# Two-layer graph message passing with encoder, layer normalisation and output projection

A Trainium2 kernel in raw Bass, and a series of changes to it. Each change is traced through the code, then its result is given.

The kernel encodes the node features, builds per-layer tables `a_table` and `b_table` in DRAM, the first layer's from 512-column wide chunks, and runs two message-passing layers and an output projection. In each layer the gpsimd engine gathers `a_table` rows by source index, the sync engine loads a 128-row `window` of `b_table`, and the tensor engine picks rows and sums messages with one-hot matrices while the scalar and vector engines copy, apply the ReLU and accumulate. Groups of 512 edges rotate through 8 slots of `src_ix`, `rows` and `window`, and through 2 copies of `onehot`, `spread`, `pre` and `msg`; node updates run in 256-column chunks beside later blocks and after the edges. If a flag computed on the chip finds that some group does not fit its window or starts below its `floor`, `all_windows` replaces `few_windows`. The engines are ordered by semaphores alone, and the ring semaphores are first raised by `SLOTS` so that the first waits pass.

## The inputs

The reference program's inputs, by name, type and shape:

~~~text
x: float32 [6250, 128]
src: int32 [206250]
dst: int32 [206250]
L0_gnn_W_enc: float32 [128, 128]
L0_gnn_b_enc: float32 [128]
L0_gnn_Wm1: float32 [2, 128, 256]
L0_gnn_bm1: float32 [2, 128]
L0_gnn_Wm2: float32 [2, 128, 128]
L0_gnn_bm2: float32 [2, 128]
L0_gnn_Wu: float32 [2, 128, 256]
L0_gnn_bu: float32 [2, 128]
L0_gnn_gamma: float32 [2, 128]
L0_gnn_beta: float32 [2, 128]
L0_gnn_W_out: float32 [128, 128]
L0_gnn_b_out: float32 [128]
~~~

## The kernel

This version passes the check below.

~~~python
import numpy as np
FEAT = 128
TILE = 128
TPG = 4
GROUP = TILE * TPG
WIN = 128
CHUNK = 256
WIDE = 512
SLOTS = 8
HALF = SLOTS // 2
BLOCK = 2 * SLOTS
LEAD = 2
LAYERS = 2
EPS = 1e-5
NO_NODE = 1 << 20
def sizes(nodes, edges):
    groups = -(-edges // GROUP)
    npad = -(-nodes // WIN) * WIN
    chunks = -(-npad // CHUNK)
    blocks = (groups - 1) // BLOCK
    beside = max(0, min(blocks - LEAD, chunks - 1))
    tail = int(beside == blocks - LEAD and 0 < beside < chunks - 1)
    return groups, npad, -(-groups // 128), chunks, -(-npad // WIDE), blocks, beside, tail
def build(nc, d, nodes, edges):
    import concourse.bass as bass
    from concourse import mybir
    from contextlib import ExitStack
    fp32, bf16, i32 = mybir.dt.float32, mybir.dt.bfloat16, mybir.dt.int32
    ALU, ACT = mybir.AluOpType, mybir.ActivationFunctionType
    AX = mybir.AxisListType
    GROUPS, NPAD, PER_ROW, CHUNKS, WIDES, BLOCKS, BESIDE, TAIL = sizes(nodes, edges)
    WINDOWS = NPAD // WIN
    PARTS = 3
    TOP = NPAD - WIN
    ctx = ExitStack()
    with ctx:
        def sb(name, shape, dt=fp32):
            return ctx.enter_context(nc.sbuf_tensor(name, shape, dt))
        def sem(name):
            return ctx.enter_context(nc.semaphore(name))
        a_table = [nc.dram_tensor(f"a_table{l}", (NPAD, FEAT), fp32, kind="Internal").ap() for l in range(LAYERS)]
        b_table = [nc.dram_tensor(f"b_table{l}", (NPAD, PARTS * FEAT), bf16, kind="Internal").ap() for l in range(LAYERS)]
        base_dram = nc.dram_tensor("base_dram", (128, PER_ROW), fp32, kind="Internal").ap()
        xT = sb("xT", [FEAT, NPAD])
        hT = sb("hT", [FEAT, NPAD])
        acc = sb("acc", [FEAT, NPAD])
        degree = sb("degree", [1, NPAD])
        dst_i = sb("dst_i", [TILE, GROUPS * TPG], i32)
        dst_f = sb("dst_f", [TILE, GROUPS * TPG])
        rel = sb("rel", [TILE, GROUPS * TPG])
        base_all = sb("base_all", [128, 128 * PER_ROW])
        base_row = sb("base_row", [1, 128 * PER_ROW], i32)
        w_enc = sb("w_enc", [FEAT, FEAT])
        w_out = sb("w_out", [FEAT, FEAT])
        w_m1 = sb("w_m1", [FEAT, LAYERS, 2 * FEAT])
        w_m2 = sb("w_m2", [FEAT, LAYERS, FEAT])
        w_uh = sb("w_uh", [FEAT, LAYERS, FEAT])
        w_ua = sb("w_ua", [FEAT, LAYERS, FEAT])
        cols = sb("cols", [FEAT, 2 + 3 * LAYERS])
        bm2_row = sb("bm2_row", [1, LAYERS, FEAT])
        bm1_all = sb("bm1_all", [128, LAYERS, FEAT])
        iota_i = sb("iota_i", [128, 128], i32)
        part_i = sb("part_i", [128, 1], i32)
        win_i = sb("win_i", [128, WINDOWS], i32)
        iota = sb("iota", [128, 128])
        part = sb("part", [128, 1])
        win_start = sb("win_start", [128, WINDOWS])
        ident = sb("ident", [128, 128])
        ones_col = sb("ones_col", [128, 1])
        averager = sb("averager", [128, 128])
        eps_col = sb("eps_col", [128, 1])
        zeros = sb("zeros", [FEAT, CHUNK])
        gmin = sb("gmin", [128, PER_ROW])
        gmax = sb("gmax", [128, PER_ROW])
        base = sb("base", [128, PER_ROW])
        spans = sb("spans", [128, PER_ROW])
        floor = sb("floor", [128, PER_ROW])
        unfit = sb("unfit", [128, 2, PER_ROW])
        unfit_any = sb("unfit_any", [128, 1])
        flag = sb("flag", [1, 1], i32)
        src_ix = sb("src_ix", [TILE, SLOTS, TPG], i32)
        rows = sb("rows", [TILE, SLOTS, GROUP])
        window = sb("window", [WIN, SLOTS, PARTS * FEAT], bf16)
        onehot = sb("onehot", [TILE, 2, GROUP])
        spread = sb("spread", [WIN, 2, GROUP], bf16)
        pre = sb("pre", [TILE, 2, GROUP])
        msg = sb("msg", [TILE, 2, GROUP])
        rel_win = sb("rel_win", [TILE, TPG])
        h_new = sb("h_new", [FEAT, 2, WIDE])
        a_stage = sb("a_stage", [128, 2, WIDE // 128, FEAT])
        b_stage = sb("b_stage", [128, 2, WIDE // 128, PARTS, FEAT], bf16)
        b_full = sb("b_full", [128, 2, WIDE // 128, FEAT])
        b_rest = sb("b_rest", [128, 2, WIDE // 128, FEAT])
        agg_s = sb("agg_s", [FEAT, CHUNK])
        u_s = sb("u_s", [FEAT, CHUNK])
        dev = sb("dev", [FEAT, CHUNK])
        sq = sb("sq", [FEAT, CHUNK])
        std = sb("std", [FEAT, CHUNK])
        rstd = sb("rstd", [FEAT, CHUNK])
        y_out = sb("y_out", [FEAT, CHUNK])
        RUN = PER_ROW * GROUP
        assert 2 * RUN <= SLOTS * GROUP
        flat_rows = rows[:, :, :].rearrange("p s e -> p (s e)")
        dst_g = flat_rows[:, 0:RUN].bitcast(i32)
        dst_gf = flat_rows[:, RUN:2 * RUN]
        dst_gv = flat_rows[:, 0:RUN]
        ps = ctx.enter_context(nc.psum_tensor("ps", [128, 8, 512], fp32))
        flipped, picked, summed_ps = ps[:, 0:2, :], ps[:, 2:4, :], ps[:, 4:6, :]
        by_part = lambda bank: ps[:, bank, :].rearrange("p (k f) -> p k f", f=FEAT)
        enc_ps = [ps[:, q, :] for q in range(2)]
        a0_ps, b0_ps = [by_part(2), by_part(3)], [by_part(4), by_part(5)]
        agg_ps, upd_ps, mean_ps, var_ps = (ps[:, 6 + k % 2, 0:CHUNK] for k in range(4))
        a1_ps, b1_ps = by_part(6), by_part(7)
        inputs_in = sem("inputs_in")
        x_in = sem("x_in")
        dst_in = sem("dst_in")
        iotas_made = sem("iotas_made")
        consts_made = sem("consts_made")
        cleared = sem("cleared")
        dve_step = sem("dve_step")
        unfit_found = sem("unfit_found")
        unfit_counted = sem("unfit_counted")
        flag_ready = sem("flag_ready")
        base_found = sem("base_found")
        base_stored = sem("base_stored")
        base_spread = sem("base_spread")
        rows_of_base = sem("rows_of_base")
        rel_ready = sem("rel_ready")
        enc_ready = sem("enc_ready")
        agg_ready = sem("agg_ready")
        agg_copied = sem("agg_copied")
        upd_ready = sem("upd_ready")
        u_ready = sem("u_ready")
        mean_ready = sem("mean_ready")
        dev_ready = sem("dev_ready")
        sq_ready = sem("sq_ready")
        var_ready = sem("var_ready")
        std_ready = sem("std_ready")
        rstd_ready = sem("rstd_ready")
        norm_ready = sem("norm_ready")
        h_ready = sem("h_ready")
        h_kept = sem("h_kept")
        table_ready = sem("table_ready")
        a_staged = sem("a_staged")
        b_full_ready = sem("b_full_ready")
        b_hi_ready = sem("b_hi_ready")
        b_rest_ready = sem("b_rest_ready")
        b_mid_ready = sem("b_mid_ready")
        b_staged = sem("b_staged")
        a0_stored = [sem(f"a0_stored{q}") for q in range(2)]
        b0_stored = [sem(f"b0_stored{q}") for q in range(2)]
        a1_stored = sem("a1_stored")
        b1_stored = sem("b1_stored")
        acc_cleared = sem("acc_cleared")
        proj_ready = sem("proj_ready")
        out_ready = sem("out_ready")
        y_stored = sem("y_stored")
        src_ready = [sem(f"src_ready{k}") for k in range(2)]
        rows_ready = [sem(f"rows_ready{k}") for k in range(SLOTS)]
        window_ready = [sem(f"window_ready{k}") for k in range(SLOTS)]
        onehot_ready = sem("onehot_ready")
        flipped_ready = sem("flipped_ready")
        spread_ready = sem("spread_ready")
        picked_ready = sem("picked_ready")
        pre_ready = sem("pre_ready")
        msg_ready = sem("msg_ready")
        summed_ready = sem("summed_ready")
        added = sem("added")
        edges_done = sem("edges_done")
        g_src_ready = sem("g_src_ready")
        g_rows_ready = sem("g_rows_ready")
        g_window_ready = sem("g_window_ready")
        g_rel_ready = sem("g_rel_ready")
        g_onehot_ready = sem("g_onehot_ready")
        g_flipped_ready = sem("g_flipped_ready")
        g_spread_ready = sem("g_spread_ready")
        g_picked_ready = sem("g_picked_ready")
        g_pre_ready = sem("g_pre_ready")
        g_msg_ready = sem("g_msg_ready")
        g_summed_ready = sem("g_summed_ready")
        g_added = sem("g_added")
        WEIGHTS = ("w_enc", "w_m1", "cols", "w_out", "w_m2", "w_uh", "w_ua", "bm2_row", "floor")
        LOADS = 16 * (len(WEIGHTS) + 1)
        block = ctx.enter_context(nc.Block())
        def in_wides(eng, body):
            pairs = max(1, (WIDES - 2) // 2)
            for c in range(min(2, WIDES)):
                body(c, c, 0, width(c))
            if pairs > 1:
                with eng.Fori(1, pairs) as i:
                    for q in range(2):
                        body(i * 2 + q, q, i, WIDE)
            for c in range(2 * pairs, WIDES):
                body(c, c % 2, c // 2, width(c))
        def width(c):
            return NPAD - c * WIDE if isinstance(c, int) and c == WIDES - 1 else WIDE
        def is_last_wide(c):
            return isinstance(c, int) and c == WIDES - 1
        def early(c):
            return isinstance(c, int) and c < 2
        def in_blocks(eng, body):
            plain = min(LEAD, BLOCKS)
            if plain:
                with eng.Fori(0, plain) as b:
                    body(b, BLOCK, None)
            if BESIDE:
                with eng.Fori(LEAD, LEAD + BESIDE) as b:
                    body(b, BLOCK, b - LEAD)
            for b in range(plain + BESIDE, BLOCKS):
                body(b, BLOCK, None)
            body(BLOCKS, GROUPS - BLOCKS * BLOCK, BESIDE if TAIL else None)
        def steps_beside(i, n):
            return range(i * BLOCK // n, (i + 1) * BLOCK // n)
        def in_rest(eng, first, step, layer):
            def body(c, w):
                for k in range(BLOCK):
                    step(layer, c, k, w)
            if CHUNKS - 1 > first:
                with eng.Fori(first, CHUNKS - 1) as c:
                    body(c, CHUNK)
            body(CHUNKS - 1, NPAD - (CHUNKS - 1) * CHUNK)
        def is_last(b, i):
            return isinstance(b, int) and b * BLOCK + i == GROUPS - 1
        def fills(layer, b, i):
            return b * (BLOCK // SLOTS) + i // SLOTS + 1 + layer * -(-(GROUPS - i % SLOTS) // SLOTS)
        def half_fills(layer, b, i):
            first = i % SLOTS // HALF * HALF
            return b * (BLOCK // SLOTS) + i // SLOTS + 1 + layer * -(-(GROUPS - first) // SLOTS)
        def load_starts(engine, b, i, n):
            _, starts = nc.values_load_multi_w_load_instructions(
                base_row[0:1, bass.ds(b * BLOCK + i, min(SLOTS, n - i))], engines=[engine], min_val=0, max_val=TOP,
                skip_runtime_bounds_check_because="the starts were clamped to 0..TOP where they were found")
            return starts
        def chunk(buf, c, w):
            return buf[:, bass.ds(c * CHUNK, w)]
        def wide(buf, c, w):
            return buf[:, bass.ds(c * WIDE, w)]
        def norms(layer, c, again):
            return c if layer == 0 else CHUNKS + c * 2 + again
        def by_node(table, start, w):
            return table[bass.ds(start, w), :].rearrange("(k p) f -> p k f", p=128)
        def a_rows(q, w):
            return a_stage[:, q, 0:w // 128, :]
        def b_rows(q, w):
            return b_stage[:, q, 0:w // 128, :, :].rearrange("p k t f -> p k (t f)")
        @block.sync
        def _(sp):
            sp.dma_start(dst_g, d["dst_groups"]).then_inc(dst_in, 16)
            sp.dma_start(xT[:, :], d["xT"]).then_inc(x_in, 16)
            for name, buf in zip(WEIGHTS, (w_enc, w_m1, cols, w_out, w_m2, w_uh, w_ua, bm2_row, floor)):
                view = buf[:, :, :] if len(buf.shape) == 3 else buf[:, :]
                sp.dma_start(view, d[name]).then_inc(inputs_in, 16)
            sp.dma_start(bm1_all[:, :, :], d["bm1"].rearrange("(o l) f -> o l f", o=1).broadcast_to([128, LAYERS, FEAT])
                         ).then_inc(inputs_in, 16)
            sp.dma_start(dst_i[:, :], d["dst_tiles"]).then_inc(dst_in, 16)
            sp.wait_ge(base_found, 1)
            sp.dma_start(base_dram, base[:, :]).then_inc(base_stored, 16)
            sp.wait_ge(base_stored, 16)
            sp.dma_start(base_all[:, :], base_dram.rearrange("(o p) k -> o (p k)", o=1).broadcast_to([128, 128 * PER_ROW])
                         ).then_inc(base_spread, 16)
            def store_tables(c, q, r, w):
                sp.wait_ge(a_staged, c + 1)
                sp.nop(nofuse=True)
                sp.dma_start(by_node(a_table[0], c * WIDE, w), a_rows(q, w)).then_inc(a0_stored[q], 16)
                if not early(c) or c == 1:
                    store_b(c - 1, 1 - q, WIDE)
            def store_b(c, q, w):
                sp.wait_ge(b_staged, c + 1)
                sp.nop(nofuse=True)
                sp.dma_start(by_node(b_table[0], c * WIDE, w), b_rows(q, w)).then_inc(b0_stored[q], 16)
            in_wides(sp, store_tables)
            store_b(WIDES - 1, (WIDES - 1) % 2, width(WIDES - 1))
            def few_windows(layer):
                def body(b, n, c):
                    for i in range(n):
                        g, slot = b * BLOCK + i + layer * GROUPS, i % SLOTS
                        if slot == 0:
                            starts = load_starts(mybir.EngineType.SP, b, i, n)
                        if slot % HALF == 0:
                            m = min(HALF, n - i)
                            sp.wait_ge(pre_ready, g + m)
                            sp.nop(nofuse=True)
                            sp.dma_start(src_ix[:, slot:slot + m, :].rearrange("p s t -> p (s t)"),
                                         d["src_tiles"][:, bass.ds((b * BLOCK + i) * TPG, m * TPG)]
                                         ).then_inc(src_ready[slot // HALF], 16)
                        if i == 0:
                            for q in range(2) if layer == 0 else ():
                                sp.wait_ge(b0_stored[q], 16 * ((WIDES + 1 - q) // 2))
                            if layer:
                                sp.wait_ge(b1_stored, CHUNKS * 16)
                        sp.wait_ge(picked_ready, g + 1)
                        sp.dma_start(window[:, slot, :], b_table[layer][bass.ds(starts[slot], WIN), :]
                                     ).then_inc(window_ready[slot], 16)
                if layer:
                    sp.wait_ge(pre_ready, layer * GROUPS + SLOTS)
                in_blocks(sp, body)
            def all_windows(layer):
                for q in range(2) if layer == 0 else ():
                    sp.wait_ge(b0_stored[q], 16 * ((WIDES + 1 - q) // 2))
                if layer:
                    sp.wait_ge(b1_stored, CHUNKS * 16)
                with sp.Fori(0, GROUPS) as g:
                    n = g + layer * GROUPS
                    sp.wait_ge(g_added, n * WINDOWS + 1)
                    sp.nop(nofuse=True)
                    sp.dma_start(src_ix[:, 0, :], d["src_tiles"][:, bass.ds(g * TPG, TPG)]).then_inc(g_src_ready, 16)
                    with sp.Fori(0, WINDOWS) as w:
                        sp.wait_ge(g_added, n * WINDOWS + w + 1)
                        sp.nop(nofuse=True)
                        sp.dma_start(window[:, 0, :], b_table[layer][bass.ds(w * WIN, WIN), :]).then_inc(g_window_ready, 16)
            sp.wait_ge(flag_ready, 1)
            many = sp.value_load(flag[0:1, 0:1], min_val=0, max_val=1)
            sp.wait_ge(rows_of_base, 1)
            for layer in range(LAYERS):
                with sp.If(many == 0):
                    few_windows(layer)
                with sp.Else():
                    all_windows(layer)
            sp.wait_ge(y_stored, CHUNKS * 16)
        @block.gpsimd
        def _(pool):
            pool.iota(iota_i[:, :], pattern=[[1, 128]], base=0, channel_multiplier=0).then_inc(iotas_made, 1)
            pool.iota(part_i[:, :], pattern=[[0, 1]], base=0, channel_multiplier=1).then_inc(iotas_made, 1)
            pool.iota(win_i[:, :], pattern=[[WIN, WINDOWS]], base=0, channel_multiplier=0).then_inc(iotas_made, 1)
            pool.memset(acc[:, :], 0.0).then_inc(cleared, 1)
            pool.memset(degree[:, :], 0.0).then_inc(cleared, 1)
            pool.wait_ge(flag_ready, 1)
            many = pool.value_load(flag[0:1, 0:1], min_val=0, max_val=1)
            def gather(layer, slot, t, done):
                pool.indirect_dma_start(
                    out=rows[:, slot, t * FEAT:(t + 1) * FEAT], out_offset=None, in_=a_table[layer][:, :],
                    in_offset=bass.IndirectOffsetOnAxis(ap=src_ix[:, slot, t:t + 1], axis=0)).then_inc(done, 16)
            def few_windows(layer):
                def body(b, n, c):
                    for i in range(n):
                        slot = i % SLOTS
                        if slot % HALF == 0:
                            pool.wait_ge(src_ready[slot // HALF], half_fills(layer, b, i) * 16)
                            pool.nop(nofuse=True)
                        pool.wait_ge(pre_ready, b * BLOCK + i + layer * GROUPS + 1)
                        pool.nop(nofuse=True)
                        for t in range(TPG):
                            gather(layer, slot, t, rows_ready[slot])
                in_blocks(pool, body)
            def all_windows(layer):
                with pool.Fori(0, GROUPS) as g:
                    pool.wait_ge(g_src_ready, (g + layer * GROUPS + 1) * 16)
                    pool.nop(nofuse=True)
                    for t in range(TPG):
                        gather(layer, 0, t, g_rows_ready)
            for layer in range(LAYERS):
                if layer:
                    pool.wait_ge(a1_stored, CHUNKS * 16)
                else:
                    for q in range(2):
                        pool.wait_ge(a0_stored[q], 16 * ((WIDES + 1 - q) // 2))
                        pool.nop(nofuse=True)
                    pool.wait_ge(unfit_found, 1)
                pool.nop(nofuse=True)
                with pool.If(many == 0):
                    few_windows(layer)
                with pool.Else():
                    all_windows(layer)
        @block.tensor
        def _(pe):
            def tables(layer, h, w, a_out, b_out):
                for out, of in ((a_out, 0), (b_out, FEAT)):
                    for k in range(w // 128):
                        last = nc.tensor.matmul(out[:, k, :], h[:, k * 128:(k + 1) * 128],
                                                w_m1[:, layer, of:of + FEAT], start=True, stop=True)
                last.then_inc(table_ready, 1)
            pe.wait_ge(consts_made, 1)
            pe.wait_ge(unfit_found, 1)
            nc.tensor.matmul(ps[0:1, 7, 0:1], unfit_any[:, :], ones_col[:, :], start=True, stop=True).then_inc(unfit_counted, 1)
            def encode(c, q, w):
                nc.tensor.matmul(enc_ps[q][:, 0:w], w_enc[:, :], wide(xT, c, w), start=True, stop=True).then_inc(enc_ready, 1)
            def stage0(c, q, r, w):
                if not is_last_wide(c):
                    encode(c + 1, 1 - q, width(c + 1))
                pe.wait_ge(h_ready, c + 1)
                if not early(c):
                    pe.wait_ge(a_staged, c - 1)
                    pe.wait_ge(b_full_ready, c - 1)
                tables(0, h_new[:, q, :], w, a0_ps[q], b0_ps[q])
            pe.wait_ge(inputs_in, LOADS)
            pe.wait_ge(x_in, 16)
            encode(0, 0, width(0))
            in_wides(pe, stage0)
            pe.wait_ge(flag_ready, 1)
            many = pe.value_load(flag[0:1, 0:1], min_val=0, max_val=1)
            pe.wait_ge(b_staged, WIDES)
            pe.wait_ge(a_staged, WIDES)
            def mean(m, w):
                pe.wait_ge(u_ready, m + 1)
                nc.tensor.matmul(mean_ps[:, 0:w], averager[:, :], u_s[:, 0:w], start=True, stop=True).then_inc(mean_ready, 1)
            def var(m, w):
                pe.wait_ge(sq_ready, m + 1)
                nc.tensor.matmul(var_ps[:, 0:w], averager[:, :], sq[:, 0:w], start=True, stop=True).then_inc(var_ready, 1)
            def step(layer, c, k, w):
                n = c + layer * CHUNKS
                if k == 0:
                    if layer == 0:
                        pe.wait_ge(b_staged, n + WIDES)
                    else:
                        pe.wait_ge(std_ready, norms(layer, c, 0))
                    nc.tensor.matmul(agg_ps[:, 0:w], w_m2[:, layer, :], chunk(acc, c, w), start=True, stop=False)
                    nc.tensor.matmul(agg_ps[:, 0:w], bm2_row[:, layer, :], chunk(degree, c, w), start=False, stop=True
                                     ).then_inc(agg_ready, 1)
                    nc.tensor.matmul(upd_ps[:, 0:w], w_uh[:, layer, :], chunk(hT, c, w), start=True, stop=False)
                elif k == 1:
                    pe.wait_ge(agg_copied, n + 1)
                    nc.tensor.matmul(upd_ps[:, 0:w], w_ua[:, layer, :], agg_s[:, 0:w], start=False, stop=True
                                     ).then_inc(upd_ready, 1)
                elif k == 2:
                    mean(norms(layer, c, 0), w)
                elif k == 3:
                    var(norms(layer, c, 0), w)
                elif k == 5:
                    pe.wait_ge(h_ready, n + WIDES + 1)
                    if layer == 0:
                        tables(1, h_new[:, 0, :], w, a1_ps, b1_ps)
                    else:
                        nc.tensor.matmul(agg_ps[:, 0:w], w_out[:, :], h_new[:, 0, 0:w], start=True, stop=True
                                         ).then_inc(proj_ready, 1)
                elif k == 6 and layer == 1:
                    mean(norms(layer, c, 1), w)
                elif k == 7 and layer == 1:
                    var(norms(layer, c, 1), w)
            def flip(q, done):
                for t in range(TPG):
                    at = slice(t * 128, (t + 1) * 128)
                    last = nc.tensor.transpose(flipped[:, q, at], onehot[:, q, at], ident[:, :])
                last.then_inc(done, 1)
            def pick(slot, q, done):
                for t in range(TPG):
                    at = slice(t * 128, (t + 1) * 128)
                    for p in range(PARTS):
                        last = nc.tensor.matmul(picked[:, q, at], spread[:, q, at],
                                                window[:, slot, p * FEAT:(p + 1) * FEAT],
                                                start=(p == 0), stop=(p == PARTS - 1))
                last.then_inc(done, 1)
            def count_edges(layer, q):
                for t in range(TPG if layer == 0 else 0):
                    at = slice(t * 128, (t + 1) * 128)
                    nc.tensor.matmul(summed_ps[0:1, q, WIN:2 * WIN], ones_col[:, :], onehot[:, q, at],
                                     start=(t == 0), stop=(t == TPG - 1))
            def sum_up(q, done):
                for t in range(TPG):
                    at = slice(t * 128, (t + 1) * 128)
                    last = nc.tensor.matmul(summed_ps[:, q, 0:WIN], msg[:, q, at], onehot[:, q, at],
                                            start=(t == 0), stop=(t == TPG - 1))
                last.then_inc(done, 1)
            def few_windows(layer):
                def flip_group(g, q):
                    pe.wait_ge(onehot_ready, g + SLOTS + 1)
                    pe.wait_ge(spread_ready, g + SLOTS - 1)
                    flip(q, flipped_ready)
                def body(b, n, c):
                    for i in range(n):
                        g, q = b * BLOCK + i + layer * GROUPS, i % 2
                        pe.wait_ge(spread_ready, g + SLOTS + 1)
                        pe.wait_ge(window_ready[i % SLOTS], fills(layer, b, i) * 16)
                        pe.wait_ge(pre_ready, g + SLOTS - 1)
                        pick(i % SLOTS, q, picked_ready)
                        if not is_last(b, i):
                            flip_group(g + 1, 1 - q)
                        if c is not None:
                            if i == 0:
                                pe.wait_ge(added, g + SLOTS)
                            for k in steps_beside(i, n):
                                step(layer, c, k, CHUNK)
                        pe.wait_ge(added, g + SLOTS - 1)
                        count_edges(layer, q)
                        pe.wait_ge(msg_ready, g + SLOTS + 1)
                        sum_up(q, summed_ready)
                flip_group(layer * GROUPS, 0)
                in_blocks(pe, body)
                pe.wait_ge(edges_done, layer + 1)
                in_rest(pe, BESIDE + TAIL, step, layer)
            def all_windows(layer):
                with pe.Fori(0, GROUPS) as g:
                    with pe.Fori(0, WINDOWS) as w:
                        n = (g + layer * GROUPS) * WINDOWS + w
                        pe.wait_ge(g_onehot_ready, n + 1)
                        flip(0, g_flipped_ready)
                        pe.wait_ge(g_spread_ready, n + 1)
                        pe.wait_ge(g_window_ready, n * 16 + 16)
                        pick(0, 0, g_picked_ready)
                        pe.wait_ge(g_msg_ready, n + 1)
                        count_edges(layer, 0)
                        sum_up(0, g_summed_ready)
                pe.wait_ge(edges_done, layer + 1)
                in_rest(pe, 0, step, layer)
            for layer in range(LAYERS):
                with pe.If(many == 0):
                    few_windows(layer)
                with pe.Else():
                    all_windows(layer)
        @block.scalar
        def _(act):
            def copy_a(n, q, w, a_out):
                act.wait_ge(table_ready, n + 1)
                nc.scalar.activation(a_rows(q, w), a_out[:, 0:w // 128, :], ACT.Copy).then_inc(a_staged, 1)
            def b_hi(n, q, w):
                act.wait_ge(b_full_ready, n + 1)
                nc.scalar.activation(b_stage[:, q, 0:w // 128, 0, :], b_full[:, q, 0:w // 128, :], ACT.Copy).then_inc(b_hi_ready, 1)
            def b_mid(n, q, w):
                act.wait_ge(b_rest_ready, n + 1)
                nc.scalar.activation(b_stage[:, q, 0:w // 128, 1, :], b_rest[:, q, 0:w // 128, :], ACT.Copy).then_inc(b_mid_ready, 1)
            def encoded(c, q, w):
                act.wait_ge(enc_ready, c + 1)
                if not early(c):
                    act.wait_ge(h_kept, c - 1)
                nc.scalar.activation(h_new[:, q, 0:w], enc_ps[q][:, 0:w], ACT.Identity, bias=cols[:, 0:1]).then_inc(h_ready, 1)
            def stage0(c, q, r, w):
                if not is_last_wide(c):
                    encoded(c + 1, 1 - q, width(c + 1))
                if not early(c):
                    act.wait_ge(a0_stored[q], r * 16)
                copy_a(c, q, w, a0_ps[q])
                if not early(c) or c == 1:
                    b_mid(c - 1, 1 - q, WIDE)
                if not early(c):
                    act.wait_ge(b0_stored[q], r * 16)
                b_hi(c, q, w)
            act.wait_ge(inputs_in, LOADS)
            encoded(0, 0, width(0))
            in_wides(act, stage0)
            b_mid(WIDES - 1, (WIDES - 1) % 2, width(WIDES - 1))
            act.wait_ge(flag_ready, 1)
            many = act.value_load(flag[0:1, 0:1], min_val=0, max_val=1)
            for q in range(2):
                act.wait_ge(a0_stored[q], 16 * ((WIDES + 1 - q) // 2))
                act.wait_ge(b0_stored[q], 16 * ((WIDES + 1 - q) // 2))
            def square(m, w):
                act.wait_ge(dev_ready, m + 1)
                nc.scalar.activation(sq[:, 0:w], dev[:, 0:w], ACT.Square).then_inc(sq_ready, 1)
            def root(m, w):
                act.wait_ge(var_ready, m + 1)
                nc.scalar.activation(std[:, 0:w], var_ps[:, 0:w], ACT.Sqrt, bias=eps_col[:, :]).then_inc(std_ready, 1)
            def step(layer, c, k, w):
                n = c + layer * CHUNKS
                if k == 0:
                    act.wait_ge(agg_ready, n + 1)
                    nc.scalar.activation(agg_s[:, 0:w], agg_ps[:, 0:w], ACT.Copy).then_inc(agg_copied, 1)
                elif k == 2:
                    square(norms(layer, c, 0), w)
                elif k == 3:
                    root(norms(layer, c, 0), w)
                elif k == 5 and layer == 0:
                    copy_a(n + WIDES, 0, w, a1_ps)
                    act.wait_ge(a_staged, n + WIDES + 1)
                    act.dma_start(by_node(a_table[1], c * CHUNK, w), a_rows(0, w)).then_inc(a1_stored, 16)
                elif k == 6 and layer == 0:
                    b_hi(n + WIDES, 0, w)
                    nc.scalar.activation(chunk(hT, c, w), h_new[:, 0, 0:w], ACT.Copy).then_inc(h_kept, 1)
                elif k == 7 and layer == 0:
                    b_mid(n + WIDES, 0, w)
                elif k == 9 and layer == 0:
                    act.wait_ge(b_staged, n + WIDES + 1)
                    act.dma_start(by_node(b_table[1], c * CHUNK, w), b_rows(0, w)).then_inc(b1_stored, 16)
                elif k == 12 and layer == 0:
                    act.wait_ge(a1_stored, (c + 1) * 16)
                    act.wait_ge(b1_stored, (c + 1) * 16)
                elif k == 6:
                    square(norms(layer, c, 1), w)
                elif k == 7:
                    root(norms(layer, c, 1), w)
                elif k == 9:
                    act.wait_ge(out_ready, c + 1)
                    act.dma_start(d["yT"][:, bass.ds(c * CHUNK, w)], y_out[:, 0:w]).then_inc(y_stored, 16)
                elif k == 12:
                    act.wait_ge(y_stored, (c + 1) * 16)
            def few_windows(layer):
                def spread_group(g, q):
                    act.wait_ge(flipped_ready, g + SLOTS + 1)
                    act.wait_ge(picked_ready, g + SLOTS - 1)
                    nc.scalar.activation(spread[:, q, :], flipped[:, q, :], ACT.Copy).then_inc(spread_ready, 1)
                def body(b, n, c):
                    for i in range(n):
                        g, q = b * BLOCK + i + layer * GROUPS, i % 2
                        act.wait_ge(pre_ready, g + SLOTS + 1)
                        act.wait_ge(summed_ready, g + SLOTS - 1)
                        nc.scalar.activation(msg[:, q, :], pre[:, q, :], ACT.Relu).then_inc(msg_ready, 1)
                        if not is_last(b, i):
                            spread_group(g + 1, 1 - q)
                        if c is not None:
                            for k in steps_beside(i, n):
                                step(layer, c, k, CHUNK)
                spread_group(layer * GROUPS, 0)
                in_blocks(act, body)
                in_rest(act, BESIDE + TAIL, step, layer)
            def all_windows(layer):
                with act.Fori(0, GROUPS) as g:
                    with act.Fori(0, WINDOWS) as w:
                        n = (g + layer * GROUPS) * WINDOWS + w
                        act.wait_ge(g_flipped_ready, n + 1)
                        nc.scalar.activation(spread[:, 0, :], flipped[:, 0, :], ACT.Copy).then_inc(g_spread_ready, 1)
                        act.wait_ge(g_pre_ready, n + 1)
                        nc.scalar.activation(msg[:, 0, :], pre[:, 0, :], ACT.Relu).then_inc(g_msg_ready, 1)
                in_rest(act, 0, step, layer)
            for layer in range(LAYERS):
                with act.If(many == 0):
                    few_windows(layer)
                with act.Else():
                    all_windows(layer)
        @block.vector
        def _(dve):
            steps = [0]
            def link(ins):
                steps[0] += 1
                ins.then_inc(dve_step, 1)
                dve.wait_ge(dve_step, steps[0])
            for ring in (onehot_ready, flipped_ready, spread_ready, picked_ready, pre_ready, msg_ready,
                         summed_ready, added):
                dve.sem_inc(ring, SLOTS)
            dve.sem_inc(g_added, 1)
            nc.vector.memset(ones_col[:, :], 1.0)
            nc.vector.memset(averager[:, :], 1.0 / FEAT)
            nc.vector.memset(eps_col[:, :], EPS)
            nc.vector.memset(zeros[:, :], 0.0)
            dve.wait_ge(iotas_made, 3)
            nc.vector.tensor_copy(iota[:, :], iota_i[:, :])
            nc.vector.tensor_copy(win_start[:, :], win_i[:, :])
            link(nc.vector.tensor_copy(part[:, :], part_i[:, :]))
            nc.vector.tensor_scalar(ident[:, :], iota[:, :], part[:, 0:1], None, ALU.is_equal).then_inc(consts_made, 1)
            dve.wait_ge(dst_in, 16 * 2)
            link(nc.vector.tensor_copy(dst_gf, dst_g))
            by_group = lambda buf: buf.rearrange("p (k e) -> p k e", e=GROUP)
            nc.vector.tensor_reduce(gmin[:, :], by_group(dst_gf), AX.X, ALU.min)
            link(nc.vector.scalar_tensor_tensor(dst_gv, dst_gf, float(NO_NODE), dst_gf, ALU.is_lt, ALU.mult))
            nc.vector.tensor_reduce(gmax[:, :], by_group(dst_gv), AX.X, ALU.max)
            nc.vector.tensor_scalar(base[:, :], gmin[:, :], float(TOP), 0.0, ALU.min, ALU.max).then_inc(base_found, 1)
            dve.wait_ge(base_found, 1)
            dve.wait_ge(inputs_in, LOADS)
            nc.vector.tensor_tensor(unfit[:, 1, :], floor[:, :], base[:, :], ALU.is_gt)
            link(nc.vector.tensor_tensor(spans[:, :], gmax[:, :], base[:, :], ALU.subtract))
            link(nc.vector.tensor_scalar(unfit[:, 0, :], spans[:, :], float(WIN), None, ALU.is_ge))
            nc.vector.tensor_reduce(unfit_any[:, :], unfit[:, :, :], AX.XY, ALU.max).then_inc(unfit_found, 1)
            dve.wait_ge(unfit_counted, 1)
            nc.vector.tensor_scalar(flag[:, :], ps[0:1, 7, 0:1], 0.0, None, ALU.is_gt).then_inc(flag_ready, 1)
            def b_full_step(stage, n, q, w, b_out):
                dve.wait_ge(table_ready, n + 1)
                nc.vector.tensor_tensor(b_full[:, q, 0:w // 128, :], b_out[:, 0:w // 128, :],
                                        bm1_all[:, stage:stage + 1, :].broadcast_to([128, w // 128, FEAT]),
                                        ALU.add).then_inc(b_full_ready, 1)
            def b_rest_step(n, q, w):
                dve.wait_ge(b_hi_ready, n + 1)
                nc.vector.tensor_tensor(b_rest[:, q, 0:w // 128, :], b_full[:, q, 0:w // 128, :],
                                        b_stage[:, q, 0:w // 128, 0, :], ALU.subtract).then_inc(b_rest_ready, 1)
            def b_lo_step(n, q, w):
                dve.wait_ge(b_mid_ready, n + 1)
                nc.vector.tensor_tensor(b_stage[:, q, 0:w // 128, 2, :], b_rest[:, q, 0:w // 128, :],
                                        b_stage[:, q, 0:w // 128, 1, :], ALU.subtract).then_inc(b_staged, 1)
            def stage0(c, q, r, w):
                dve.wait_ge(h_ready, c + 1)
                nc.vector.tensor_copy(wide(hT, c, w), h_new[:, q, 0:w]).then_inc(h_kept, 1)
                b_full_step(0, c, q, w, b0_ps[q])
                if not early(c) or c == 1:
                    b_lo_step(c - 1, 1 - q, WIDE)
                b_rest_step(c, q, w)
            in_wides(dve, stage0)
            b_lo_step(WIDES - 1, (WIDES - 1) % 2, width(WIDES - 1))
            dve.wait_ge(flag_ready, 1)
            many = dve.value_load(flag[0:1, 0:1], min_val=0, max_val=1)
            dve.wait_ge(base_spread, 16)
            nc.vector.tensor_copy(base_row[:, :], base_all[0:1, :]).then_inc(rows_of_base, 1)
            dve.wait_ge(rows_of_base, 1)
            link(nc.vector.tensor_copy(dst_f[:, :], dst_i[:, :]))
            nc.vector.tensor_tensor(rel[:, :].rearrange("p (g t) -> p g t", t=TPG),
                                    dst_f[:, :].rearrange("p (g t) -> p g t", t=TPG),
                                    base_all[:, 0:GROUPS].rearrange("p (g o) -> p g o", o=1).broadcast_to([128, GROUPS, TPG]),
                                    ALU.subtract).then_inc(rel_ready, 1)
            dve.wait_ge(rel_ready, 1)
            dve.wait_ge(cleared, 2)
            def deviation(m, w):
                dve.wait_ge(mean_ready, m + 1)
                nc.vector.tensor_tensor(dev[:, 0:w], u_s[:, 0:w], mean_ps[:, 0:w], ALU.subtract).then_inc(dev_ready, 1)
            def inverse(m, w):
                dve.wait_ge(std_ready, m + 1)
                nc.vector.reciprocal(rstd[:, 0:w], std[:, 0:w]).then_inc(rstd_ready, 1)
                dve.wait_ge(rstd_ready, m + 1)
            def step(layer, c, k, w):
                n = c + layer * CHUNKS
                bu, gamma, beta = (cols[:, 2 + 3 * layer + j:3 + 3 * layer + j] for j in range(3))
                if k == 1:
                    dve.wait_ge(upd_ready, n + 1)
                    nc.vector.scalar_tensor_tensor(u_s[:, 0:w], upd_ps[:, 0:w], bu, chunk(hT, c, w), ALU.add, ALU.add
                                                   ).then_inc(u_ready, 1)
                    if layer + 1 < LAYERS:
                        nc.vector.tensor_copy(chunk(acc, c, w), zeros[:, 0:w]).then_inc(acc_cleared, 1)
                elif k == 2:
                    deviation(norms(layer, c, 0), w)
                elif k == 4:
                    inverse(norms(layer, c, 0), w)
                    nc.vector.tensor_tensor(rstd[:, 0:w], rstd[:, 0:w], dev[:, 0:w], ALU.mult).then_inc(norm_ready, 1)
                    dve.wait_ge(h_kept, c + WIDES if layer == 0 else CHUNKS + WIDES)
                    dve.wait_ge(norm_ready, n + 1)
                    nc.vector.tensor_scalar(h_new[:, 0, 0:w], rstd[:, 0:w], gamma, beta, ALU.mult, ALU.add
                                            ).then_inc(h_ready, 1)
                elif k == 5 and layer == 0:
                    b_full_step(1, n + WIDES, 0, w, b1_ps)
                elif k == 7 and layer == 0:
                    b_rest_step(n + WIDES, 0, w)
                elif k == 8 and layer == 0:
                    b_lo_step(n + WIDES, 0, w)
                elif k == 5:
                    dve.wait_ge(proj_ready, c + 1)
                    nc.vector.scalar_tensor_tensor(u_s[:, 0:w], agg_ps[:, 0:w], cols[:, 1:2], chunk(xT, c, w), ALU.add, ALU.add
                                                   ).then_inc(u_ready, 1)
                elif k == 6 and layer == 1:
                    deviation(norms(layer, c, 1), w)
                elif k == 8:
                    inverse(norms(layer, c, 1), w)
                    nc.vector.tensor_tensor(y_out[:, 0:w], rstd[:, 0:w], dev[:, 0:w], ALU.mult).then_inc(out_ready, 1)
            def one_hots(rel_cols, q):
                return nc.vector.tensor_tensor(
                    onehot[:, q, :].rearrange("p (t n) -> p t n", t=TPG),
                    iota[:, :].rearrange("p (o n) -> p o n", o=1).broadcast_to([TILE, TPG, WIN]),
                    rel_cols.rearrange("p (t o) -> p t o", o=1).broadcast_to([TILE, TPG, WIN]), ALU.is_equal)
            def add_sums(layer, start, q, done):
                at = bass.ds(start, WIN)
                last = nc.vector.tensor_tensor(acc[:, at], acc[:, at], summed_ps[:, q, 0:WIN], ALU.add)
                if layer == 0:
                    last = nc.vector.tensor_tensor(degree[:, at], degree[:, at], summed_ps[0:1, q, WIN:2 * WIN], ALU.add)
                last.then_inc(done, 1)
            def few_windows(layer):
                def onehot_group(g_in_layer, q):
                    dve.wait_ge(summed_ready, g_in_layer + layer * GROUPS + SLOTS - 1)
                    one_hots(rel[:, bass.ds(g_in_layer * TPG, TPG)], q).then_inc(onehot_ready, 1)
                def body(b, n, c):
                    for i in range(n):
                        g, q, slot = b * BLOCK + i + layer * GROUPS, i % 2, i % SLOTS
                        if slot == 0:
                            starts = load_starts(mybir.EngineType.DVE, b, i, n)
                        if not is_last(b, i):
                            onehot_group(b * BLOCK + i + 1, 1 - q)
                        dve.wait_ge(rows_ready[slot], fills(layer, b, i) * (16 * TPG))
                        dve.wait_ge(picked_ready, g + SLOTS + 1)
                        dve.wait_ge(msg_ready, g + SLOTS - 1)
                        nc.vector.tensor_tensor(pre[:, q, :], rows[:, slot, :], picked[:, q, :], ALU.add
                                                ).then_inc(pre_ready, 1)
                        if c is not None:
                            for k in steps_beside(i, n):
                                step(layer, c, k, CHUNK)
                        dve.wait_ge(summed_ready, g + SLOTS + 1)
                        dve.wait_ge(added, g + SLOTS)
                        add_sums(layer, starts[slot], q, added)
                onehot_group(0, 0)
                in_blocks(dve, body)
                dve.wait_ge(added, (layer + 1) * GROUPS + SLOTS)
                dve.sem_inc(edges_done, 1)
                in_rest(dve, BESIDE + TAIL, step, layer)
            def all_windows(layer):
                with dve.Fori(0, GROUPS) as g:
                    with dve.Fori(0, WINDOWS) as w:
                        n = (g + layer * GROUPS) * WINDOWS + w
                        nc.vector.tensor_scalar(rel_win[:, :], dst_f[:, bass.ds(g * TPG, TPG)],
                                                win_start[:, bass.ds(w, 1)], None, ALU.subtract).then_inc(g_rel_ready, 1)
                        dve.wait_ge(g_rel_ready, n + 1)
                        one_hots(rel_win[:, :], 0).then_inc(g_onehot_ready, 1)
                        dve.wait_ge(g_rows_ready, (g + layer * GROUPS + 1) * (16 * TPG))
                        dve.wait_ge(g_picked_ready, n + 1)
                        nc.vector.tensor_tensor(pre[:, 0, :], rows[:, 0, :], picked[:, 0, :], ALU.add
                                                ).then_inc(g_pre_ready, 1)
                        dve.wait_ge(g_summed_ready, n + 1)
                        add_sums(layer, w * WIN, 0, g_added)
                        dve.wait_ge(g_added, n + 2)
                dve.sem_inc(edges_done, 1)
                in_rest(dve, 0, step, layer)
            for layer in range(LAYERS):
                with dve.If(many == 0):
                    few_windows(layer)
                with dve.Else():
                    all_windows(layer)
def kernel(**inputs):
    import numpy as _np
    import concourse.bacc as _bacc
    from concourse import mybir as _mybir
    from concourse.bass_utils import run_bass_kernel_spmd as _run
    a = {k.removeprefix("L0_gnn_"): _np.asarray(v) for k, v in inputs.items()}
    nodes, edges = a["x"].shape[0], a["src"].shape[0]
    groups, npad, per_row, _, _, _, beside, tail = sizes(nodes, edges)
    def turned(w):
        return _np.ascontiguousarray(_np.swapaxes(w, -1, -2))
    def by_input(w):
        return _np.ascontiguousarray(_np.swapaxes(w, 0, 1))
    xT = _np.zeros((FEAT, npad), a["x"].dtype)
    xT[:, :nodes] = a["x"].T
    src = _np.zeros(groups * GROUP, a["src"].dtype)
    src[:edges] = a["src"]
    dst = _np.full(128 * per_row * GROUP, NO_NODE, a["dst"].dtype)
    dst[:edges] = a["dst"]
    begun = _np.clip(_np.arange(128 * per_row) // BLOCK - LEAD + 1, 0, beside + tail)
    m1 = turned(a["Wm1"])
    u = turned(a["Wu"])
    per_layer = [a[k][l] for l in range(LAYERS) for k in ("bu", "gamma", "beta")]
    arrays = {
        "xT": xT,
        "src_tiles": _np.ascontiguousarray(src.reshape(groups * TPG, TILE).T),
        "dst_tiles": _np.ascontiguousarray(dst[:groups * GROUP].reshape(groups * TPG, TILE).T),
        "dst_groups": dst.reshape(128, per_row * GROUP),
        "w_enc": turned(a["W_enc"]),
        "w_out": turned(a["W_out"]),
        "w_m1": by_input(_np.concatenate([m1[:, :FEAT], m1[:, FEAT:]], axis=2)),
        "w_m2": by_input(turned(a["Wm2"])),
        "w_uh": by_input(u[:, :FEAT]),
        "w_ua": by_input(u[:, FEAT:]),
        "cols": _np.ascontiguousarray(_np.stack([a["b_enc"], a["b_out"], *per_layer], axis=1)),
        "floor": (begun * CHUNK).astype(_np.float32).reshape(128, per_row),
        "bm1": a["bm1"],
        "bm2_row": a["bm2"].reshape(1, LAYERS, FEAT),
    }
    nc = _bacc.Bacc("TRN2", target_bir_lowering=False, num_devices=1)
    d = {k: nc.dram_tensor("in_" + k, v.shape, _mybir.dt.from_np(v.dtype), kind="ExternalInput").ap() for k, v in arrays.items()}
    d["yT"] = nc.dram_tensor("yT", (FEAT, npad), _mybir.dt.float32, kind="ExternalOutput").ap()
    build(nc, d, nodes, edges)
    r = _run(nc, [{"in_" + k: v for k, v in arrays.items()}], core_ids=[0])
    return _np.ascontiguousarray(r.results[0]["yT"][:, :nodes].T)
~~~

## The check

Each version is built for the chip and then run in the instruction-level simulator with its race detector on. The run must end, and the outputs must be finite and agree with the reference within bounds. A version can fail by a data race (a PSUM bank conflict among them), a semaphore race, a deadlock, NaN or inf, wrong values, a read of memory that it has not written, or a refusal by the build. The simulator fills memory that was never written with NaN and refuses most reads of bytes that still belong to an earlier tile.

## Change 1, to the kernel above

~~~diff
--- before.py
+++ after.py
@@ -89,8 +89,8 @@
         h_new = sb("h_new", [FEAT, 2, WIDE])
         a_stage = sb("a_stage", [128, 2, WIDE // 128, FEAT])
         b_stage = sb("b_stage", [128, 2, WIDE // 128, PARTS, FEAT], bf16)
-        b_full = sb("b_full", [128, 2, WIDE // 128, FEAT])
-        b_rest = sb("b_rest", [128, 2, WIDE // 128, FEAT])
+        b_full = sb("b_full", [128, WIDE // 128, FEAT])
+        b_rest = sb("b_rest", [128, WIDE // 128, FEAT])
         agg_s = sb("agg_s", [FEAT, CHUNK])
         u_s = sb("u_s", [FEAT, CHUNK])
         dev = sb("dev", [FEAT, CHUNK])
@@ -503,10 +503,10 @@
                 nc.scalar.activation(a_rows(q, w), a_out[:, 0:w // 128, :], ACT.Copy).then_inc(a_staged, 1)
             def b_hi(n, q, w):
                 act.wait_ge(b_full_ready, n + 1)
-                nc.scalar.activation(b_stage[:, q, 0:w // 128, 0, :], b_full[:, q, 0:w // 128, :], ACT.Copy).then_inc(b_hi_ready, 1)
+                nc.scalar.activation(b_stage[:, q, 0:w // 128, 0, :], b_full[:, 0:w // 128, :], ACT.Copy).then_inc(b_hi_ready, 1)
             def b_mid(n, q, w):
                 act.wait_ge(b_rest_ready, n + 1)
-                nc.scalar.activation(b_stage[:, q, 0:w // 128, 1, :], b_rest[:, q, 0:w // 128, :], ACT.Copy).then_inc(b_mid_ready, 1)
+                nc.scalar.activation(b_stage[:, q, 0:w // 128, 1, :], b_rest[:, 0:w // 128, :], ACT.Copy).then_inc(b_mid_ready, 1)
             def encoded(c, q, w):
                 act.wait_ge(enc_ready, c + 1)
                 if not early(c):
@@ -639,23 +639,23 @@
             nc.vector.tensor_reduce(unfit_any[:, :], unfit[:, :, :], AX.XY, ALU.max).then_inc(unfit_found, 1)
             dve.wait_ge(unfit_counted, 1)
             nc.vector.tensor_scalar(flag[:, :], ps[0:1, 7, 0:1], 0.0, None, ALU.is_gt).then_inc(flag_ready, 1)
-            def b_full_step(stage, n, q, w, b_out):
+            def b_full_step(stage, n, w, b_out):
                 dve.wait_ge(table_ready, n + 1)
-                nc.vector.tensor_tensor(b_full[:, q, 0:w // 128, :], b_out[:, 0:w // 128, :],
+                nc.vector.tensor_tensor(b_full[:, 0:w // 128, :], b_out[:, 0:w // 128, :],
                                         bm1_all[:, stage:stage + 1, :].broadcast_to([128, w // 128, FEAT]),
                                         ALU.add).then_inc(b_full_ready, 1)
             def b_rest_step(n, q, w):
                 dve.wait_ge(b_hi_ready, n + 1)
-                nc.vector.tensor_tensor(b_rest[:, q, 0:w // 128, :], b_full[:, q, 0:w // 128, :],
+                nc.vector.tensor_tensor(b_rest[:, 0:w // 128, :], b_full[:, 0:w // 128, :],
                                         b_stage[:, q, 0:w // 128, 0, :], ALU.subtract).then_inc(b_rest_ready, 1)
             def b_lo_step(n, q, w):
                 dve.wait_ge(b_mid_ready, n + 1)
-                nc.vector.tensor_tensor(b_stage[:, q, 0:w // 128, 2, :], b_rest[:, q, 0:w // 128, :],
+                nc.vector.tensor_tensor(b_stage[:, q, 0:w // 128, 2, :], b_rest[:, 0:w // 128, :],
                                         b_stage[:, q, 0:w // 128, 1, :], ALU.subtract).then_inc(b_staged, 1)
             def stage0(c, q, r, w):
                 dve.wait_ge(h_ready, c + 1)
                 nc.vector.tensor_copy(wide(hT, c, w), h_new[:, q, 0:w]).then_inc(h_kept, 1)
-                b_full_step(0, c, q, w, b0_ps[q])
+                b_full_step(0, c, w, b0_ps[q])
                 if not early(c) or c == 1:
                     b_lo_step(c - 1, 1 - q, WIDE)
                 b_rest_step(c, q, w)
@@ -699,7 +699,7 @@
                     nc.vector.tensor_scalar(h_new[:, 0, 0:w], rstd[:, 0:w], gamma, beta, ALU.mult, ALU.add
                                             ).then_inc(h_ready, 1)
                 elif k == 5 and layer == 0:
-                    b_full_step(1, n + WIDES, 0, w, b1_ps)
+                    b_full_step(1, n + WIDES, w, b1_ps)
                 elif k == 7 and layer == 0:
                     b_rest_step(n + WIDES, 0, w)
                 elif k == 8 and layer == 0:
~~~

This change drops the two-deep `q` dimension from `b_full` and `b_rest`, so every wide chunk in `stage0` uses one copy of each, and `b_full_step` loses its `q` argument. Two things are to be checked: whether `b_full_step` overwrites `b_full` only after `b_hi` and `b_rest_step` of the previous chunk have read it, and whether `b_rest_step` overwrites `b_rest` only after the previous `b_mid` and `b_lo_step` have read it.

On the vector engine, `stage0` for chunk 0 ends with `b_rest_step`, which waits for `b_hi_ready >= 1`, reads `b_full` and increments `b_rest_ready`. So `b_hi` of chunk 0 is finished there. Chunk 1 runs a `tensor_copy` into `hT`, then `b_full_step`, which waits for `table_ready >= 2` and writes the same `b_full`. The tensor engine reaches that count after `h_ready >= 2`; chunk 1 is `early`, so its other waits are skipped. The only wait on `b_rest_ready` is in `b_mid`, and for chunk 0 it stands behind `copy_a` of chunk 1, which itself needs `table_ready >= 2`.

No semaphore therefore reports the read of `b_full` finished before the overwrite. The Trainium skill's page "VectorE: DVE Perf Modes" calls the drain between ops no data-visibility fence; it measures a write followed by a read, and the race detector asks for completion here too.

For `b_rest`, `b_lo_step` of chunk 0 waits for `b_mid`, but its own read directly precedes the write by `b_rest_step` of chunk 1 with nothing on `b_staged` between. This second race comes later in the queue.

Verdict: it fails with a data race.

Result: the version failed with a data race.

~~~text
RaceCondition: Single-core race (core 0)
WRITE(b_full) without proper synchronization with prior op READ(b_full) which is DVE instruction #21, but this WRITE is only synchronized with DVE instructions through #20.
Prior Instruction I-6264 : DVE TensorTensor wait:S[b_hi_ready]>=1 out=[dt.float32@b_rest_set:[[512, 128], [1, 512]]] in=[dt.float32@b_full_set:[[512, 128], [1, 512]], dt.bfloat16@b_stage_set:[[3072, 128], [384, 4], [1, 128]]] op=AluOpType.subtract  update:S[b_rest_ready]++1
Current Instruction I-6268 : DVE TensorTensor wait:S[table_ready]>=2 out=[dt.float32@b_full_set:[[512, 128], [1, 512]]] in=[dt.float32@ps_set+2560:[[4096, 128], [1, 512]], dt.float32@bm1_all_set:[[256, 128], [0, 4], [1, 128]]] op=AluOpType.add  update:S[b_full_ready]++1
~~~

## Change 2, to the kernel above

~~~diff
--- before.py
+++ after.py
@@ -637,8 +637,6 @@
             link(nc.vector.tensor_tensor(spans[:, :], gmax[:, :], base[:, :], ALU.subtract))
             link(nc.vector.tensor_scalar(unfit[:, 0, :], spans[:, :], float(WIN), None, ALU.is_ge))
             nc.vector.tensor_reduce(unfit_any[:, :], unfit[:, :, :], AX.XY, ALU.max).then_inc(unfit_found, 1)
-            dve.wait_ge(unfit_counted, 1)
-            nc.vector.tensor_scalar(flag[:, :], ps[0:1, 7, 0:1], 0.0, None, ALU.is_gt).then_inc(flag_ready, 1)
             def b_full_step(stage, n, q, w, b_out):
                 dve.wait_ge(table_ready, n + 1)
                 nc.vector.tensor_tensor(b_full[:, q, 0:w // 128, :], b_out[:, 0:w // 128, :],
@@ -659,6 +657,9 @@
                 if not early(c) or c == 1:
                     b_lo_step(c - 1, 1 - q, WIDE)
                 b_rest_step(c, q, w)
+                if isinstance(c, int) and c == max(WIDES - 2, 0):
+                    dve.wait_ge(unfit_counted, 1)
+                    nc.vector.tensor_scalar(flag[:, :], ps[0:1, 7, 0:1], 0.0, None, ALU.is_gt).then_inc(flag_ready, 1)
             in_wides(dve, stage0)
             b_lo_step(WIDES - 1, (WIDES - 1) % 2, width(WIDES - 1))
             dve.wait_ge(flag_ready, 1)
~~~

This change moves the vector engine's wait on `unfit_counted` and its write of `flag` from before `in_wides` into `stage0`, behind a test on the chunk index `c`. Two things are to be checked: whether the test holds for exactly one call that `in_wides` makes, with no engine needing `flag_ready` earlier, and whether the count in `ps[0:1, 7, 0:1]` stays untouched until `flag` is computed.

`in_wides` passes plain integers for chunks 0 and 1 and for `range(2 * pairs, WIDES)`, and loop expressions otherwise. With `pairs = max(1, (WIDES - 2) // 2)`, `2 * pairs` is at most `WIDES - 2` once `WIDES` is 4 or more, so `WIDES - 2` falls in the last range, once. For 3 it is chunk 1, and for 1 or 2 it is chunk 0, again once. The awaited `unfit_counted` is incremented by the tensor engine before its first `encode`, from inputs the vector engine made before `in_wides`. The tensor, scalar and sync engines wait on `flag_ready` only after their own chunk loops, and the gpsimd engine, which waits early, supplies nothing to `stage0` after that wait. The circle cannot close.

The count lies in bank 7. During `stage0` the tensor engine writes `enc_ps` in banks 0 and 1, `a0_ps` in 2 and 3, and `b0_ps` in 4 and 5. Bank 7 is next written through `upd_ps`, `var_ps` or `b1_ps` in `step`, which the tensor engine reaches only after `pe.wait_ge(flag_ready, 1)`. That semaphore rises when the read of the count completes.

Verdict: it passes the check.

Result: the version passed the check.

## Change 3, to the kernel above

~~~diff
--- before.py
+++ after.py
@@ -291,8 +291,6 @@
                         sp.wait_ge(picked_ready, g + 1)
                         sp.dma_start(window[:, slot, :], b_table[layer][bass.ds(starts[slot], WIN), :]
                                      ).then_inc(window_ready[slot], 16)
-                if layer:
-                    sp.wait_ge(pre_ready, layer * GROUPS + SLOTS)
                 in_blocks(sp, body)
             def all_windows(layer):
                 for q in range(2) if layer == 0 else ():
~~~

This change removes the sync engine's wait on `pre_ready` for `layer * GROUPS + SLOTS`, which stood before `in_blocks` in the second layer of `few_windows`. Two things are to be checked: whether the first second-layer loads into `src_ix` start only after the first layer's gathers have read those slots, and whether the first second-layer loads into `window` start only after the first layer's `pick` calls have read theirs.

`pre_ready` starts at 8 and gains one per group. The first second-layer load covers `src_ix` slots 0 to 3 and waits for `pre_ready` at `g + m`, which is GROUPS + 4. That proves `pre` only for first-layer groups 0 to GROUPS - 5, and through the `rows_ready` waits only their gathers. Slots restart at 0 with the layer, while nothing rounds `groups` up to a multiple of 8. With GROUPS = 8k + 3, the last three groups, 8k to 8k + 2, occupy slots 0 to 2 and lie outside the proof. Any remainder from 1 to 7 leaves some slot below 4 among the last four groups.

So the gather of group 8k may still be reading its indices in slot 0 when the sync engine overwrites them. The wait on `b1_stored` does not help, since it follows this load in `body`.

That same wait does protect `window`. `b1_stored` reaches `CHUNKS * 16` only after the last chunk's step in `in_rest`, behind `edges_done`. The vector engine raises `edges_done` after every group was added, and each `pre` on that path waited for `picked_ready`. The race on `src_ix` remains.

Verdict: it fails with a data race.

Result: the version failed with a data race.

~~~text
RaceCondition: Single-core race (core 0)
WRITE(src_ix) without proper synchronization with prior op READ(src_ix) that updates rows_ready0 to 3216, but this WRITE only waited on rows_ready0 >= 3200. The current op is SDMA packets on HWDGE queue of SP (qSPDynamicHW) engines 0,1,2,3,4,5,6,7,8,9,10,11,12,13,14,15 (#545 on engine 0).
Prior Instruction I-1735 :  PL DMACopy out=[dt.float32@rows_set:[[4096, 128], [1, 128]]] in=[dt.float32@a_table0_set:[[128, 6272], [1, 128]], dt.int32@src_ix_set:[[32, 128], [1, 1]], R[Pool_last_index_1733]] queue=qPoolDynamic mode=Copy oob_is_err=True cce_op=AluOpType.bypass single_packet=False ant_dge_precooked=False  update:S[rows_ready0]+=16
[cut]
~~~

## Change 4, to the kernel above

~~~diff
--- before.py
+++ after.py
@@ -666,6 +666,7 @@
             dve.wait_ge(base_spread, 16)
             nc.vector.tensor_copy(base_row[:, :], base_all[0:1, :]).then_inc(rows_of_base, 1)
             dve.wait_ge(rows_of_base, 1)
+            dve.wait_ge(dst_in, 16)
             link(nc.vector.tensor_copy(dst_f[:, :], dst_i[:, :]))
             nc.vector.tensor_tensor(rel[:, :].rearrange("p (g t) -> p g t", t=TPG),
                                     dst_f[:, :].rearrange("p (g t) -> p g t", t=TPG),
@@ -769,6 +770,8 @@
                 dve.sem_inc(edges_done, 1)
                 in_rest(dve, 0, step, layer)
             for layer in range(LAYERS):
+                if layer:
+                    dve.wait_ge(acc_cleared, CHUNKS)
                 with dve.If(many == 0):
                     few_windows(layer)
                 with dve.Else():
~~~

This change adds two waits on the vector engine: one on `dst_in` for 16 before `dst_i` is copied to `dst_f`, and one on `acc_cleared` for `CHUNKS` before the second layer. Two things are to be checked: whether the copy into `dst_f` is ordered after both loads that increment `dst_in`, and whether `acc_cleared` reaches `CHUNKS` on either path without work queued behind the wait.

Two loads increment `dst_in`, those of `dst_g` and `dst_i`, by 16 each. The vector engine executes `dve.wait_ge(dst_in, 16 * 2)` before it converts `dst_g`, and nothing lowers the semaphore. The Trainium skill's page "DMA: Bandwidth & Descriptors" says that the full increment means the data has landed, and 32 is the full sum of both. The new wait for 16 comes later on the same engine, so it passes at once, and the copy into `dst_f` keeps its order from the wait for 32.

`acc_cleared` gains one in `step` at `k == 1` of layer 0. `steps_beside(i, n)` divides the 16 steps over `n` groups, so each chunk meets `k == 1` once. In `few_windows`, `in_blocks` covers `BESIDE + TAIL` chunks and `in_rest` the others through `CHUNKS - 1`; in `all_windows`, `in_rest` starts at 0. Both paths give exactly `CHUNKS`.

Every one of these increments belongs to a vector instruction queued before the new wait, which stands after layer 0's `If` and `Else`. Their own waits are on layer 0 work alone, so none depends on anything behind the wait, and the count is reached.

Verdict: it passes the check.

Result: the version passed the check.
